# A change to a kernel

A Trainium2 kernel in raw Bass. Each change is traced through the code before it is run; then its result is given, and at the end why.

## The inputs

From the reference program:

~~~python
kernel_name = 'mk_recurrent_d1_jaxref_r8_4da4af'
~~~

The reference program's inputs, by name, type and shape:

~~~text
L0_attn_x: float32 [8, 512, 128]
L0_attn_Wkqv: float32 [4, 128, 384]
L0_attn_Wm1: float32 [4, 128, 256]
L0_attn_bm1: float32 [4, 256]
L0_attn_Wm2: float32 [4, 128, 128]
L0_attn_bm2: float32 [4, 128]
L0_attn_gn_g: float32 [4, 128]
L0_attn_gn_b: float32 [4, 128]
L0_attn_Wf1: float32 [4, 128, 256]
L0_attn_bf1: float32 [4, 256]
L0_attn_Wf2: float32 [4, 256, 128]
L0_attn_bf2: float32 [4, 128]
L0_attn_ln_g: float32 [4, 128]
L0_attn_ln_b: float32 [4, 128]
L0_ffn_gate_w: float32 [128, 8]
L0_ffn_w1: float32 [8, 128, 512]
L0_ffn_b1: float32 [8, 512]
L0_ffn_w2: float32 [8, 512, 128]
L0_ffn_b2: float32 [8, 128]
~~~

## The kernel

This version passes the check below. Parts that the changes do not touch are left out, as marked.

~~~python
import concourse.bass as bass
from concourse import mybir
from contextlib import ExitStack
def retention_moe_kernel(nc, x, Wkqv, Wm1, bm1, Wm2, bm2, gn_g, gn_b, Wf1, bf1, Wf2, bf2, ln_g, ln_b,
                         gate_w, w1, b1, w2, b2, row_floor, out):
    f32 = mybir.dt.float32
    i32 = mybir.dt.int32
    u32 = mybir.dt.uint32
    ALU = mybir.AluOpType
    ACT = mybir.ActivationFunctionType
    AX = mybir.AxisListType.X
    B, S, D = x.shape
    L = Wkqv.shape[0]
    E, FF = w1.shape[0], w1.shape[2]
    P = 128
    C = S // P
    KF = FF // P
    NT = B * C
    TOK = B * S
    SLOT_TILES = (TOK + E * (P - 1)) // P
    H1 = D + 1
    ROW = D + 2
    EPS = 1e-5
    TILE_LAG = 3
    TURN_TILES = SLOT_TILES // (L - 1)
    TILES = SLOT_TILES + TILE_LAG
    assert D == P and SLOT_TILES % (L - 1) == 0 and KF == C and TURN_TILES == 13
    x_slots = nc.dram_tensor("x_slots", [TILES * P, ROW], f32, kind="Internal").ap()
    y_rows = nc.dram_tensor("y_rows", [TOK + TILES * P, D], f32, kind="Internal").ap()
    ctx = ExitStack()
    with ctx:
        def sb(name, shape, dt=f32):
            return ctx.enter_context(nc.sbuf_tensor(name, shape, dt))
        def sem(name):
            return ctx.enter_context(nc.semaphore(name))
        pair = ctx.enter_context(nc.psum_tensor("pair", [P, 2, 512], f32))
        bank = {k: ctx.enter_context(nc.psum_tensor(f"bank{k}", [P, 512], f32)) for k in range(2, 8)}
# ... lines 38 to 43 left out
        moe_b1 = sb("moe_b1", [P, E, FF])
# ... lines 45 to 52 left out
        NPAR = 9
# ... lines 54 to 58 left out
        f1_l = sb("f1_l", [P, 2 * D])
# ... lines 60 to 65 left out
        before = sb("before", [P, P])
# ... lines 67 to 81 left out
        y_sb = sb("y_sb", [P, S])
        G_sb = sb("G_sb", [P, 2, S])
# ... lines 84 to 103 left out
        NROWS = 10 * L
# ... lines 105 to 112 left out
        TE = NT * E
# ... lines 114 to 141 left out
        xtT = sb("xtT", [P, P])
        h_in = sb("h_in", [P, FF])
# ... lines 144 to 166 left out
        pe_g, pe_a, pe_w2, pe_gn, pe_f1 = sem("pe_g"), sem("pe_a"), sem("pe_w2"), sem("pe_gn"), sem("pe_f1")
# ... lines 168 to 173 left out
        gn_done, y_done, G_done = sem("gn_done"), sem("y_done"), sem("G_done")
# ... lines 175 to 179 left out
        pe_xt, xtT_done, pe_h, hb_done, h_done = sem("pe_xt"), sem("xtT_done"), sem("pe_h"), sem("hb_done"), sem("h_done")
# ... lines 181 to 185 left out
        def need(eng, s, v):
            if not isinstance(v, int) or v > 0:
                eng.wait_ge(s, v)
        def alone(eng, s, v):
            eng.wait_ge(s, v)
            if not isinstance(v, int):
                eng.sem_inc(passed, 1)
        def steps(eng, step, turns, width, lag):
            for t in range(width):
                step(0, t)
            with eng.Fori(1, turns) as l:
                for t in range(width):
                    step(l, t)
            for t in range(lag):
                step(turns, t)
        def at(l, t, late, width, count):
            b, l = (t - late) % width, l + (t - late) // width
            if isinstance(l, int) and (l < 0 or l * width + b >= count):
                return None
            return l * width + b, b, l
        LB = L * B
        LAG = 3
        EARLY, LATE, LATER, LAST = range(4)
        TURNS = [[LATE] if t in (0, 3, 5) else [EARLY, LATE] for t in range(B)]
        assert sum(map(len, TURNS)) == TURN_TILES
        def turn(l, t, place):
            if isinstance(l, int) and (l == 0 or l >= L):
                if l == 0 and t == B - 1 and place != EARLY:
                    j = place - LATE
                    return j, TURN_TILES - TILE_LAG + j
                return None
            if place not in TURNS[t]:
                return None
            k = sum(map(len, TURNS[:t])) + TURNS[t].index(place)
            return (l - 1) * TURN_TILES + TILE_LAG + k, k
        def turns_before(l, t, place):
            if isinstance(l, int) and l == 0:
                return max(0, place - LATE) if t == B - 1 else 0
            if isinstance(l, int) and l >= L:
                return TILES
            k = sum(map(len, TURNS[:t])) + sum(p < place for p in TURNS[t])
            return (l - 1) * TURN_TILES + TILE_LAG + k
        def expert(eng, loaded, j, k, behind):
            if behind == TILE_LAG and k >= 2:
                return loaded[k - 2]
            e = eng.value_load(tile_e[0:1, bass.ds(j - behind, 1)], min_val=0, max_val=E - 1)
            if behind == 1:
                loaded[k] = e
            return e
        def first_turns(j):
            return isinstance(j, int) and j < TILE_LAG
        def buffer_of(k):
            return k % 4 if k < 12 else 4
        def used_before(l, k):
            return (l - 1) * (3 if k < 12 else 1) + (k // 4 if k < 12 else 0)
        @block.sync
        def _(sp):
            def load_x(b):
                sp.dma_start(x_sb[:, b * C:(b + 1) * C, :],
                             x[b].rearrange("(c p) d -> p c d", p=P)).then_inc(x_in[b], 16)
# ... lines 246 to 273 left out
            sp.wait_ge(filled_out, 32)
            sp.dma_start(moe_b1[:, :, :], b1.partition_broadcast(P)).then_inc(bias1_in, 16)
            sp.wait_ge(scattered, 16 * NT)
            def load_tile(j, k):
                if not isinstance(j, int):
                    alone(sp, pe_xt, j - TILE_LAG + 1)
                q = buffer_of(k)
                sp.dma_start(xt[q][:, :], x_slots[bass.ds(j * P, P), :]).then_inc(xt_in[q], 16)
            for j in range(TILE_LAG):
                load_tile(j, TURN_TILES - TILE_LAG + j)
# ... lines 284 to 289 left out
            for q in range(5):
                sp.wait_ge(yt_out[q], 16 * (1 + used_before(L, q if q < 4 else 12)))
            sp.wait_ge(pe_h, TILES - 1)
            for b in range(B):
# ... lines 294 to 301 left out
        def _(pool):
# ... lines 303 to 319 left out
            pool.iota(iota_e[:, :], pattern=[[1, E]], base=-E, channel_multiplier=0,
                      allow_small_or_imprecise_dtypes=True).then_inc(ids_made, 1)
            pool.iota(tile_at[:, :], pattern=[[1, TILES]], base=0, channel_multiplier=0,
                      allow_small_or_imprecise_dtypes=True).then_inc(ids_made, 1)
            pool.iota(filled[:, :], pattern=[[P, NT]], base=0, channel_multiplier=0,
                      allow_small_or_imprecise_dtypes=True).then_inc(ids_made, 1)
            def ln_pow(k, b):
                pool.wait_ge(ln_var, k + 1)
                pool.tensor_tensor(ln_rs[:, b % 2, :], ln_ve[:, b % 2, :], half_neg[:, :], ALU.pow)\
                    .then_inc(ln_rstd, 1)
# ... lines 330 to 332 left out
            def set_m(l):
                need(pool, pe_q, (l + 1) * B)
                pool.tensor_copy(m_l[:, :], next_m[:, l, :]).then_inc(m_set, 1)
            def set_w(l):
                need(pool, pe_a, l * B)
                need(pool, th_done, l * B)
                need(pool, gg_done, l * B)
                need(pool, act_done, l * B)
                pool.tensor_copy(par[:, GATE_B:VAL_B + 1], all_par[:, l, GATE_B:VAL_B + 1])
                pool.tensor_copy(w_l[:, :], all_w[:, l, :]).then_inc(w_set, 1)
            def set_w2(l):
                need(pool, pe_w2, l * B)
                need(pool, gn_affine, l * B)
                pool.tensor_copy(w2_l[:, :], all_w2[:, l, :])
                pool.tensor_copy(par[:, W2_B:GN_B + 1], all_par[:, l, W2_B:GN_B + 1]).then_inc(w2_set, 1)
            def set_f1(l):
                need(pool, G_done, l * B * 2)
                pool.tensor_copy(par[:, F_B:F_B + 2], all_par[:, l, F_B:F_B + 2])
                pool.tensor_copy(f1_l[:, :], all_f1[:, l, :]).then_inc(f1_set, 1)
            def set_f2(l):
                need(pool, pe_z, l * B)
                pool.tensor_copy(f2_l[:, :, :], all_f2[:, l, :, :]).then_inc(f2_set, 1)
            def set_ln(l):
                need(pool, hT_done, l * B)
                need(pool, htok_done, l * B)
                pool.tensor_copy(par[:, LN_G:LN_B + 1], all_par[:, l, LN_G:LN_B + 1])
                pool.tensor_copy(lg_l[:, :], all_lg[:, l, :])
                pool.tensor_copy(lb_l[:, :], all_lb[:, l, :]).then_inc(ln_set, 1)
# ... lines 361 to 365 left out
            pool.wait_ge(ln_in, 32)
            def scatter(first, last):
                for k in range(first, last):
                    pool.indirect_dma_start(x_slots[:, :], bass.IndirectOffsetOnAxis(ap=pos[:, k:k + 1], axis=0),
                                            xn[:, k, :], None).then_inc(scattered, 16)
            def step(l, t):
                first = isinstance(l, int) and l == 0
                ends = isinstance(l, int) and l == L
                if not ends and t in (1, 2):
                    (set_w2 if t == 1 else set_f2)(l)
                if w := at(l, t, 3, B, LB):
                    n, b, _ = w
                    if b == 0:
                        pool.wait_ge(ln_set, w[2] + 1)
                    pool.wait_ge(z_done, n + 1)
                    pool.tensor_tensor(hg[:, :, :], zhat[:, b % 2, :, :],
                                       lg_l[:, :].unsqueeze(1).broadcast_to([P, C, D]), ALU.mult)\
                        .then_inc(hg_done, 1)
                    pool.wait_ge(hg_done, n + 1)
                    pool.tensor_tensor(htok[:, b * C:(b + 1) * C, 0:D], hg[:, :, :],
                                       lb_l[:, :].unsqueeze(1).broadcast_to([P, C, D]), ALU.add)\
                        .then_inc(htok_done, 1)
                tile_rows(l, t, EARLY)
                if first and t >= 2:
                    if t == 2:
                        pool.wait_ge(route_done, 1)
                        pool.wait_ge(filled_out, 32)
                    scatter(NT * (t - 2) // (B - 2), NT * (t - 1) // (B - 2))
                if not ends and t in (0, 1, 2, B - 1):
                    {0: set_w, 1: set_f1, 2: set_ln, B - 1: set_m}[t](l)
                tile_rows(l, t, LATE)
                if w := at(l, t, 1, B, LB):
                    pool.wait_ge(gn_var, w[0] + 1)
                    pool.tensor_tensor(gn_rs[:, :], gn_ve[:, :], half_neg[:, 0:1], ALU.pow).then_inc(gn_rstd, 1)
                if w := at(l, t, 2, B, LB):
                    ln_pow(w[0] + B, w[1])
                if w := at(l, t, 1, B, LB):
                    n, b, _ = w
                    pool.wait_ge(gn_done, n + 1)
                    pool.tensor_tensor(y_sb[:, :], gn_sb[:, :], hT[:, b, :], ALU.add).then_inc(y_done, 1)
            def tile_rows(l, t, place):
                w = turn(l, t, place)
                if w is None or first_turns(w[0]):
                    return
                j, k = w
                q = buffer_of(k)
                pool.wait_ge(yt_out[q], 16 * (1 + used_before(l, k)))
                pool.tensor_copy(tile_ids[q][:, :], slot_ids[:, bass.ds(j - TILE_LAG, 1)]).then_inc(ids_set, 1)
                alone(pool, ids_set, j - TILE_LAG + 1)
                alone(pool, yt_done, j - TILE_LAG + 1)
                pool.indirect_dma_start(y_rows[:, :], bass.IndirectOffsetOnAxis(ap=tile_ids[q][:, :], axis=0),
                                        yt[q][:, :], None).then_inc(yt_out[q], 16)
            pool.tensor_copy(m_l[:, :], next_m[:, L - 1, :]).then_inc(m_set, 1)
            for t in range(B):
# ... lines 420 to 424 left out
            for q in range(5):
                pool.indirect_dma_start(y_rows[:, :], bass.IndirectOffsetOnAxis(ap=tile_ids[q][:, :], axis=0),
                                        yt[q][:, :], None).then_inc(yt_out[q], 16)
            pool.wait_ge(ids_in, 16)
            with pool.Fori(1, L) as l:
# ... lines 430 to 439 left out
            for b in range(B):
                pool.wait_ge(e_s, b + 1)
                pool.tensor_tensor(x_sb[:, b * C:(b + 1) * C, :], x_sb[:, b * C:(b + 1) * C, :],
                                   u_sb[:, :, :] if b % 2 else A_sb[:, :, :], ALU.add).then_inc(e_o, 1)
        @block.scalar
        def _(act):
# ... lines 446 to 449 left out
            def ln_apply(k, b, dst, src, done):
                act.wait_ge(ln_shift, k + 1)
                for c in range(C):
                    last = act.activation(dst(c), src(c), ACT.Identity, bias=ln_nb[:, b % 2, c:c + 1],
                                          scale=ln_rs[:, b % 2, c:c + 1])
                last.then_inc(done, 1)
            for b in range(B + 1):
                if b < L:
                    act.wait_ge(pe_wT, b + 1)
                    need(act, pe_prod, b - 1)
                    act.activation(wT_sb[b % 2], bank[2 + b % 2][:, 0:3 * D], ACT.Copy).then_inc(wT_done, 1)
                if b < B:
                    ln_apply(b, b, lambda c: xn[:, b * C + c, 0:D], lambda c: x_sb[:, b * C + c, :], xn_done)
                if b:
                    act.wait_ge(pe_xT, b)
                    act.activation(hT[:, b - 1, :], pair[:, (b - 1) % 2, :], ACT.Copy).then_inc(xT_done, 1)
            def tile_in(l, t, place):
                w = turn(l, t, place)
                if w is not None and not (isinstance(w[0], int) and w[0] < 2):
                    act.wait_ge(pe_hT, w[0] - 1)
                    act.activation(h_T[:, :], bank[4][:, :], ACT.Copy).then_inc(hT_copied, 1)
            def tile_gelu(l, t, place):
                w = turn(l, t, place)
                if w is not None and not (isinstance(w[0], int) and w[0] < 1):
                    act.wait_ge(hb_done, w[0])
                    act.activation(h_act[:, :], h_in[:, :], ACT.Gelu).then_inc(h_done, 1)
            def step(l, t):
                if w := at(l, t, 0, B, LB):
                    act.wait_ge(pe_q, w[0] + 1)
                    act.activation(q_sb[:, :], pair[:, 0, :], ACT.Copy).then_inc(q_done, 1)
                    if isinstance(l, int) and l == 0 and t == 0:
                        act.wait_ge(r_shift, 1)
                        act.activation(r_a[:, :, :], r_c[:, :, :], ACT.Exp).then_inc(r_exp, 1)
                if w := at(l, t, 3, B, LB):
                    n, b, _ = w
                    need(act, hg_done, n - 1)
                    ln_apply(n + B, b, lambda c: zhat[:, b % 2, c, :], lambda c: bank[7][:, c * D:(c + 1) * D], z_done)
                if w := at(l, t, 1, B, LB):
                    act.wait_ge(pe_g, w[0] + 1)
                    act.activation(th_sb[:, :], bank[3][:, :], ACT.Tanh, bias=par[:, GATE_B:GATE_B + 1],
                                   scale=0.5).then_inc(th_done, 1)
                    act.activation(gg_sb[:, :], bank[3][:, :], ACT.Identity, bias=par[:, GATE_B:GATE_B + 1],
                                   scale=0.5).then_inc(gg_done, 1)
                tile_in(l, t, EARLY)
                if w := at(l, t, 3, B, LB):
                    n, b, _ = w
                    act.wait_ge(pe_zT, n + 1)
                    if b == 0:
                        act.wait_ge(ln_set, w[2] + 1)
                    act.activation(hT[:, b, :], pair[:, 1, :], ACT.Identity, bias=par[:, LN_B:LN_B + 1],
                                   scale=par[:, LN_G:LN_G + 1]).then_inc(hT_done, 1)
                tile_gelu(l, t, EARLY)
                if w := at(l, t, 2, B, LB):
                    for k in range(2):
                        act.wait_ge(pe_f1, w[0] * 2 + k + 1)
                        act.activation(G_sb[:, k, :], bank[4 - k][:, :], ACT.Gelu,
                                       bias=par[:, F_B + k:F_B + k + 1]).then_inc(G_done, 1)
                for place in (LATE, LATER, LAST):
                    tile_in(l, t, place)
                    if place == LATE and (w := at(l, t, 0, B, LB)):
                        act.wait_ge(pe_uT, w[0] + 1)
                        act.activation(uT_sb[:, :], bank[2][:, :], ACT.Copy).then_inc(uT_done, 1)
                    if place == LATE and (w := at(l, t, 1, B, LB)):
                        act.wait_ge(gn_affine, w[0] + 1)
                        act.activation(gn_sb[:, :], bank[6][:, :], ACT.Identity, bias=gn_bi[:, :],
                                       scale=gn_sc[:, :]).then_inc(gn_done, 1)
                    tile_gelu(l, t, place)
            steps(act, step, L, B, LAG)
            for b in range(B):
                act.wait_ge(y_in[b], 16)
                need(act, e_s, b - 1)
                if b == 0:
                    act.wait_ge(e_half, 1)
                for c in range(C):
                    k = b * C + c
                    last = act.activation((th_sb if b % 2 else gg_sb)[:, c * D:(c + 1) * D],
                                          y_tok[:, b, c * D:(c + 1) * D], ACT.Tanh, scale=half_w[:, k:k + 1])
                last.then_inc(e_th, 1)
        @block.vector
        def _(dve):
            loaded = {}
            def ln_stats(k, b, src):
                for c in range(C):
                    last = dve.bn_stats(ln_st[:, b % 2, c, :], src(c))
                last.then_inc(ln_chain, 1)
                alone(dve, ln_chain, 2 * k + 1)
                for c in range(C):
                    last = dve.bn_aggr(ln_mv[:, b % 2, c, :], ln_st[:, b % 2, c, :])
                last.then_inc(ln_chain, 1)
                dve.wait_ge(ln_chain, 2 * k + 2)
                dve.tensor_scalar(ln_ve[:, b % 2, :], ln_mv[:, b % 2, :, 1], EPS, None, ALU.add)\
                    .then_inc(ln_var, 1)
            def ln_shifts(k, b):
                dve.wait_ge(ln_rstd, k + 1)
                dve.scalar_tensor_tensor(ln_nb[:, b % 2, :], ln_mv[:, b % 2, :, 0], -1.0, ln_rs[:, b % 2, :],
                                         ALU.mult, ALU.mult).then_inc(ln_shift, 1)
            bm1T = rowsT[:, R_BM1:R_BM1 + 2 * L].rearrange("p (l k) -> p l k", k=2)
            bf1T = rowsT[:, R_BF1:R_BF1 + 2 * L].rearrange("p (l k) -> p l k", k=2)
            def products(l):
                dve.wait_ge(pe_prod, l + 1)
                src = bank[4 + l % 2]
                dve.tensor_copy(next_m[:, (l - 1) % L, :], src[:, 0:D])
                dve.tensor_copy(all_w[:, l, :], src[:, D:3 * D])
                dve.tensor_tensor(all_par[:, l, F_B:F_B + 2], bf1T[:, l, :], src[:, 3 * D:3 * D + 2],
                                  ALU.subtract).then_inc(prod_done, 1)
            for b in range(B + 1):
# ... lines 556 to 561 left out
                if b == 1:
                    dve.wait_ge(pe_rows, 1)
                    dve.tensor_copy(rowsT[:, :], bank[6][:, 0:NROWS]).then_inc(rows_done, 1)
                    dve.wait_ge(rows_done, 1)
                    dve.tensor_scalar(all_par[:, :, GATE_B], bm1T[:, :, 1], 0.5, None, ALU.mult)
                    dve.tensor_copy(all_par[:, :, VAL_B], bm1T[:, :, 0])
                    dve.tensor_copy(all_par[:, :, W2_B], rowsT[:, R_BM2:R_BM2 + L])
                    dve.tensor_copy(all_par[:, :, GN_G], rowsT[:, R_GG:R_GG + L])
                    dve.tensor_tensor(all_par[:, :, GN_B], rowsT[:, R_GB:R_GB + L], rowsT[:, R_BF2:R_BF2 + L],
                                      ALU.add)
                    dve.tensor_copy(all_par[:, :, LN_G], rowsT[:, R_LG:R_LG + L])
                    dve.tensor_copy(all_par[:, :, LN_B], rowsT[:, R_LB:R_LB + L]).then_inc(par_done, 1)
# ... lines 574 to 576 left out
            def chain(inst):
                inst.then_inc(r_step, 1)
                done[0] += 1
                dve.wait_ge(r_step, done[0])
            def over_e(v):
                return v.unsqueeze(2).broadcast_to([P, NT, E])
            def over_t(v):
                return v.unsqueeze(1).broadcast_to([P, NT, E])
            def choose():
                dve.wait_ge(ids_made, 4)
# ... lines 587 to 595 left out
                dve.wait_ge(r_exp, 1)
                chain(dve.tensor_reduce(r_sum[:, :], r_a[:, :, :], AX, ALU.add))
                chain(dve.reciprocal(weight[:, :], r_sum[:, :]))
                dve.tensor_scalar(half_w[:, :], weight[:, :], 0.5, None, ALU.mult).then_inc(e_half, 1)
            def place():
                dve.wait_ge(pe_prefix, 1)
                prefix = bank[5][:, 0:TE].rearrange("p (t e) -> p t e", e=E)
                total = bank[5][:, TE:2 * TE].rearrange("p (t e) -> p t e", e=E)
                chain(dve.tensor_copy(r_tot[:, :, :], total.rearrange("p t e -> p e t")))
                chain(dve.tensor_tensor_scan(r_cum[:, :, :].rearrange("p e t -> p (e t)"), ones[:, 0:TE],
                                             r_tot[:, :, :].rearrange("p e t -> p (e t)"), 0.0, ALU.mult, ALU.add))
                chain(dve.memset(r_prev[:, :], 0.0))
                chain(dve.tensor_copy(r_prev[:, 1:E], r_cum[:, 0:E - 1, NT - 1]))
                chain(dve.tensor_tensor(r_n[:, :], r_cum[:, :, NT - 1], r_prev[:, :], ALU.subtract))
                chain(dve.tensor_tensor(r_k[:, :, :], r_n[:, :].unsqueeze(2).broadcast_to([P, E, NT]),
                                        filled[:, :].unsqueeze(1).broadcast_to([P, E, NT]), ALU.is_gt))
                chain(dve.tensor_reduce(r_nt[:, :], r_k[:, :, :], AX, ALU.add))
                chain(dve.tensor_tensor_scan(r_end[:, :], ones[:, 0:E], r_nt[:, :], 0.0, ALU.mult, ALU.add))
                chain(dve.tensor_tensor(r_base[:, :], r_end[:, :], r_nt[:, :], ALU.subtract))
                chain(dve.scalar_tensor_tensor(r_base[:, :], r_base[:, :], float(P), r_prev[:, :], ALU.mult, ALU.subtract))
                chain(dve.tensor_tensor(r_lg[:, :, :], r_cum[:, :, :].rearrange("p e t -> p t e"), total, ALU.subtract))
                chain(dve.tensor_tensor(r_lg[:, :, :], r_lg[:, :, :], prefix, ALU.add))
                chain(dve.tensor_tensor(r_lg[:, :, :], r_lg[:, :, :], over_t(r_base[:, :]), ALU.add))
                chain(dve.tensor_tensor(r_lg[:, :, :], r_lg[:, :, :], r_oh[:, :, :], ALU.mult))
                chain(dve.tensor_reduce(posf[:, :], r_lg[:, :, :], AX, ALU.add))
                chain(dve.tensor_copy(pos[:, :], posf[:, :]))
                chain(dve.tensor_tensor(r_te[:, :, :], tile_at[:, :].unsqueeze(2).broadcast_to([P, TILES, E]),
                                        r_end[:, :].unsqueeze(1).broadcast_to([P, TILES, E]), ALU.is_ge))
                chain(dve.tensor_reduce(tile_ef[:, :], r_te[:, :, :], AX, ALU.add))
                dve.tensor_scalar(tile_e[:, :], tile_ef[:, :], float(E - 1), None, ALU.min).then_inc(route_done, 1)
            u_pair = pair[:, :, 0:2 * H1].rearrange("p k (c w) -> p k c w", c=2)
            def step(l, t):
                if w := at(l, t, 0, B, LB):
                    n, b, _ = w
                    dve.wait_ge(pe_S, n + 1)
                    dve.tensor_copy(S_sb[:, 0, :], pair[:, 1, 0:H1]).then_inc(S_part, 1)
                    for c in range(1, C - 1):
                        dve.wait_ge(S_part, n * (C - 2) + c)
                        dve.tensor_tensor(S_sb[:, c, :], pair[:, 1, c * H1:(c + 1) * H1], S_sb[:, c - 1, :], ALU.add)\
                            .then_inc(S_part if c < C - 2 else S_done, 1)
                tile_out(l, t, EARLY)
                if w := at(l, t, 0, B, LB):
                    n, b, _ = w
                    dve.wait_ge(pe_A, n + 1)
                    dve.tensor_tensor(A_sb[:, :, :], pair[:, 0, :].rearrange("p (c i) -> p c i", c=C),
                                      causal[:, :].unsqueeze(1).broadcast_to([P, C, P]), ALU.mult)\
                        .then_inc(A_done, 1)
                if w := at(l, t, 1, B, LB):
                    n, b, _ = w
                    dve.wait_ge(gg_done, n + 1)
                    dve.wait_ge(th_done, n + 1)
                    dve.scalar_tensor_tensor(gate_t[:, :], th_sb[:, :], 1.0, gg_sb[:, :], ALU.add, ALU.mult)\
                        .then_inc(gt_done, 1)
                    dve.wait_ge(gt_done, n + 1)
                    dve.wait_ge(pe_a, n + 1)
                    dve.scalar_tensor_tensor(act_sb[:, :], bank[2][:, :], par[:, VAL_B:VAL_B + 1], gate_t[:, :],
                                             ALU.add, ALU.mult).then_inc(act_done, 1)
                tile_hidden(l, t, EARLY)
                if w := at(l, t, 0, B, LB):
                    n, b, _ = w
# ... lines 656 to 668 left out
                if w := at(l, t, 1, B, LB):
                    n, b, _ = w
                    dve.wait_ge(pe_w2, n + 1)
                    if b == 0:
                        dve.wait_ge(w2_set, w[2] + 1)
                    dve.bn_stats(gs_st[:, :], bank[6][:, :]).then_inc(gs_chain, 1)
                    alone(dve, gs_chain, n * 3 + 1)
                    dve.bn_aggr(gs_mv[:, :], gs_st[:, :]).then_inc(gs_chain, 1)
                    dve.wait_ge(gs_chain, n * 3 + 2)
                    dve.tensor_tensor(gs[:, 0:1], gs_mv[:, 0:1], par[:, W2_B:W2_B + 1], ALU.add).then_inc(gs_chain, 1)
                    dve.wait_ge(gs_chain, n * 3 + 3)
                    dve.scalar_tensor_tensor(gs[:, 1:2], gs[:, 0:1], gs[:, 0:1], gs_mv[:, 1:2], ALU.mult, ALU.add)\
                        .then_inc(gs_done, 1)
                for place_ in (LATE, LATER, LAST):
                    tile_out(l, t, place_)
                    if place_ == LATE and (w := at(l, t, 1, B, LB)):
                        n, b, _ = w
                        dve.wait_ge(pe_gn, n + 1)
                        dve.tensor_copy(gn_m[:, :], bank[3][:, 0:2]).then_inc(gn_chain, 1)
                        dve.wait_ge(gn_chain, n * 4 + 1)
                        dve.scalar_tensor_tensor(gn_nv[:, :], gn_m[:, 0:1], gn_m[:, 0:1], gn_m[:, 1:2],
                                                 ALU.mult, ALU.subtract).then_inc(gn_chain, 1)
                        dve.wait_ge(gn_chain, n * 4 + 2)
                        dve.tensor_scalar(gn_ve[:, :], gn_nv[:, :], -1.0, EPS, ALU.mult, ALU.add).then_inc(gn_var, 1)
                    if place_ == LATE and (w := at(l, t, 2, B, LB)):
                        dve.wait_ge(pe_z, w[0] + 1)
                        ln_stats(w[0] + B, w[1], lambda c: bank[7][:, c * D:(c + 1) * D])
                    if place_ == LATE and (w := at(l, t, 1, B, LB)):
                        n, b, _ = w
                        dve.wait_ge(gn_rstd, n + 1)
# ... lines 699 to 702 left out
                        dve.scalar_tensor_tensor(gn_bi[:, :], gn_d[:, :], gn_sc[:, :], par[:, GN_B:GN_B + 1],
                                                 ALU.mult, ALU.add).then_inc(gn_affine, 1)
                    tile_hidden(l, t, place_)
                    if place_ == LATE and (w := at(l, t, 2, B, LB)):
                        ln_shifts(w[0] + B, w[1])
                if isinstance(l, int) and l == 0 and t < 2:
                    (choose, place)[t]()
            def tile_out(l, t, place_):
                w = turn(l, t, place_)
                if w is None or first_turns(w[0]):
                    return
                j, k = w
                q = buffer_of(k)
                e = expert(dve, loaded, j, k, TILE_LAG)
                bias = moe_b2[:, bass.ds(e, 1), :].rearrange("p a f -> p (a f)")
                dve.wait_ge(yt_out[q], 16 * (1 + used_before(l, k)))
                dve.wait_ge(pe_y, j - TILE_LAG + 1)
                dve.tensor_tensor(yt[q][:, :], bank[5][:, 0:D], bias, ALU.add).then_inc(yt_done, 1)
            def tile_hidden(l, t, place_):
                w = turn(l, t, place_)
                if w is None:
                    return
                j, k = w
                if not (isinstance(j, int) and j < 1):
                    e = expert(dve, loaded, j, k, 1)
                    bias = moe_b1[:, bass.ds(e, 1), :].rearrange("p a f -> p (a f)")
                    if isinstance(j, int) and j == 1:
                        dve.wait_ge(experts_in, 48)
                        dve.wait_ge(bias1_in, 16)
                    need(dve, h_done, j - 1)
                    dve.wait_ge(pe_h, j)
                    dve.tensor_tensor(h_in[:, :], bank[5][:, :], bias, ALU.add).then_inc(hb_done, 1)
                dve.wait_ge(pe_xt, j + 1)
                dve.tensor_copy(xtT[:, :], bank[4][:, 0:P]).then_inc(xtT_done, 1)
            steps(dve, step, L, B, LAG)
            for b in range(B):
                dve.wait_ge(e_th, b + 1)
                f = (th_sb if b % 2 else gg_sb)
                dve.scalar_tensor_tensor(f[:, :], f[:, :], 1.0, y_tok[:, b, :], ALU.add, ALU.mult).then_inc(e_t, 1)
                dve.wait_ge(e_t, b + 1)
                dve.wait_ge(e_sw, b + 1)
                need(dve, e_o, b - 1)
                dve.tensor_tensor((u_sb if b % 2 else A_sb)[:, :, :], f[:, :].rearrange("p (c d) -> p c d", c=C),
                                  sw[:, b * C:(b + 1) * C, 0:D], ALU.mult).then_inc(e_s, 1)
        @block.tensor
        def _(pe):
            mm = nc.tensor.matmul
            loaded = {}
            pe.wait_ge(const_made, 6)
            pe.wait_ge(rows_in, 16 * 8)
            pe.transpose(bank[6][:, 0:NROWS], rows[:, :], ident[0:NROWS, 0:NROWS]).then_inc(pe_rows, 1)
            def weights_T(l):
                need(pe, wT_done, l - 1)
                for j, part in enumerate((1, 0, 2)):
                    last = pe.transpose(bank[2 + l % 2][:, j * D:(j + 1) * D],
                                        wkqv_sb[:, l, part * D:(part + 1) * D], ident[:, :])
                last.then_inc(pe_wT, 1)
            def products(l):
                pe.wait_ge(wT_done, l + 1)
                need(pe, prod_done, l - 1)
                dst, src = bank[4 + l % 2], wT_sb[l % 2]
                mm(dst[:, 0:D], src[:, 0:D], src[:, D:2 * D], start=True, stop=True)
                mm(dst[:, D:3 * D], src[:, 2 * D:3 * D], wm1_sb[:, l, :], start=True, stop=True)
                for k in range(2):
                    last = mm(dst[:, 3 * D + k:3 * D + k + 1], all_f1[:, l, k * D:(k + 1) * D],
                              rowsT[:, R_BF2 + l:R_BF2 + l + 1], start=True, stop=True)
                last.then_inc(pe_prod, 1)
            for b in range(B + 1):
# ... lines 771 to 786 left out
                if b:
# ... lines 788 to 790 left out
                    for c in range(C):
                        k = (b - 1) * C + c
                        last = mm(bank[7][:, k * E:(k + 1) * E], hT[:, b - 1, c * P:(c + 1) * P], gate_sb[:, :],
                                  start=True, stop=True)
                    last.then_inc(pe_gate, 1)
            pe.wait_ge(col_made, 2)
            pe.wait_ge(prod_done, L)
            def tile_back(l, t, place, gelu_read):
                w = turn(l, t, place)
                if w is None:
                    return
                j, k = w
                if not first_turns(j):
                    e = expert(pe, loaded, j, k, TILE_LAG)
                    of_e = [moe_w2[:, bass.ds(e, 1), i, :].rearrange("p a d -> p (a d)") for i in range(KF)]
                    pe.wait_ge(hT_copied, j - 2)
                    pe.wait_ge(hb_done, j - 1)
                    for i in range(KF):
                        last = mm(bank[5][:, 0:D], h_T[:, i * P:(i + 1) * P], of_e[i],
                                  start=i == 0, stop=i == KF - 1)
                    last.then_inc(pe_y, 1)
                if not (isinstance(j, int) and j < 2):
                    pe.wait_ge(h_done, j - 1)
                    pe.wait_ge(xtT_done, j)
                    pe.wait_ge(G_done, gelu_read)
                    for i in range(KF):
                        last = pe.transpose(bank[4][:, i * P:(i + 1) * P], h_act[:, i * P:(i + 1) * P], ident[:, :])
                    last.then_inc(pe_hT, 1)
            def tile_front(l, t, place, gelu_read):
                w = turn(l, t, place)
                if w is None:
                    return
                j, k = w
                if not (isinstance(j, int) and j < 1):
                    e = expert(pe, loaded, j, k, 1)
                    of_e = moe_w1[:, bass.ds(e, 1), :].rearrange("p a f -> p (a f)")
                    if isinstance(j, int) and j == 1:
                        pe.wait_ge(experts_in, 48)
                    pe.wait_ge(xtT_done, j)
                    if isinstance(j, int):
                        need(pe, hb_done, j - 1)
                    need(pe, yt_done, j - 2)
                    mm(bank[5][:, :], xtT[:, :], of_e,
                       start=True, stop=True).then_inc(pe_h, 1)
                q = buffer_of(k)
                before_l = used_before(l, k) + (1 if q >= 2 else 0) if not isinstance(l, int) else 0
                pe.wait_ge(xt_in[q], 16 * (before_l + 1))
                need(pe, hT_copied, j - 1)
                pe.wait_ge(G_done, gelu_read)
                pe.transpose(bank[4][:, 0:P], xt[q][:, 0:D], ident[:, :]).then_inc(pe_xt, 1)
            def step(l, t):
                first = isinstance(l, int) and l == 0
                if w := at(l, t, 0, B, LB):
                    n, b, _ = w
                    tok = (lambda c: xn[:, b * C + c, 0:H1]) if first else (lambda c: htok[:, b * C + c, :])
                    if not first:
                        pe.wait_ge(htok_done, n - B + 1)
                        pe.wait_ge(hT_done, n - B + 1)
                    need(pe, u_done, n)
                    for c in range(C - 1):
                        last = mm(pair[:, 1, c * H1:(c + 1) * H1], tok(c)[:, 0:D], tok(c), start=True, stop=True)
                    last.then_inc(pe_S, 1)
                    if b == 0:
                        pe.wait_ge(m_set, w[2] + 1)
                    mm(pair[:, 0, :], m_l[:, :], hT[:, b, :], start=True, stop=True).then_inc(pe_q, 1)
                if w := at(l, t, 1, B, LB):
                    n, b, _ = w
                    pe.wait_ge(uT_done, n + 1)
                    if b == 0:
                        pe.wait_ge(w_set, w[2] + 1)
                    need(pe, gn_chain, 4 * n - 3)
                    mm(bank[3][:, :], w_l[:, D:2 * D], uT_sb[:, :], start=True, stop=True).then_inc(pe_g, 1)
                    mm(bank[2][:, :], w_l[:, 0:D], uT_sb[:, :], start=True, stop=True).then_inc(pe_a, 1)
                n2 = l * B + t - 2
                tile_back(l, t, EARLY, n2 * 2 - 1)
                if w := at(l, t, 0, B, LB):
                    n, b, _ = w
                    pe.wait_ge(q_done, n + 1)
                    for c in range(C):
                        at_c = slice(c * P, (c + 1) * P)
                        last = mm(pair[:, 0, at_c], hT[:, b, at_c], q_sb[:, at_c], start=True, stop=True)
                    last.then_inc(pe_A, 1)
                tile_front(l, t, EARLY, n2 * 2 - 1)
                if w := at(l, t, 3, B, LB):
                    n, b, _ = w
                    pe.wait_ge(z_done, n + 1)
                    need(pe, S_done, n + LAG + 1 if not (isinstance(n, int) and n + LAG >= LB) else LB)
                    need(pe, u_done, n + LAG if not (isinstance(n, int) and n + LAG >= LB) else LB)
                    for c in range(C):
                        last = pe.transpose(pair[:, 1, c * P:(c + 1) * P], zhat[:, b % 2, c, :], ident[:, :])
                    last.then_inc(pe_zT, 1)
                if w := at(l, t, 2, B, LB):
                    n, b, _ = w
                    pe.wait_ge(y_done, n + 1)
                    if b == 0:
                        pe.wait_ge(f1_set, w[2] + 1)
                    need(pe, xtT_done, turns_before(l, t, LATE))
                    need(pe, G_done, 2 * n - 1)
                    need(pe, gg_done, n + 2 if not (isinstance(n, int) and n + 2 > LB) else LB)
                    for k in range(2):
                        mm(bank[4 - k][:, :], f1_l[:, k * D:(k + 1) * D], y_sb[:, :], start=True, stop=True)\
                            .then_inc(pe_f1, 1)
                if w := at(l, t, 0, B, LB):
                    n, b, _ = w
                    tok = (lambda c: xn[:, b * C + c, 0:H1]) if first else (lambda c: htok[:, b * C + c, :])
                    pe.wait_ge(A_done, n + 1)
                    pe.wait_ge(S_done, n + 1)
                    need(pe, hT_done, n - LAG + 1)
                    for c in range(C):
                        dst = pair[:, c // 2, (c % 2) * H1:(c % 2 + 1) * H1]
                        last = mm(dst, A_sb[:, c, :], tok(c), start=True, stop=c == 0)
                        if c:
                            last = mm(dst, q_sb[:, c * P:(c + 1) * P], S_sb[:, c - 1, :], start=False, stop=True)
                    last.then_inc(pe_u, 1)
                if w := at(l, t, 1, B, LB):
                    n, b, _ = w
                    pe.wait_ge(act_done, n + 1)
                    if b == 0:
                        pe.wait_ge(w2_set, w[2] + 1)
                    need(pe, gn_done, n)
                    mm(bank[6][:, :], w2_l[:, :], act_sb[:, :], start=True, stop=True).then_inc(pe_w2, 1)
                tile_back(l, t, LATE, n2 * 2 + 1)
                if w := at(l, t, 2, B, LB):
                    n, b, _ = w
                    need(pe, z_done, n)
                    pe.wait_ge(G_done, 2 * n + 2)
                    if b == 0:
                        pe.wait_ge(f2_set, w[2] + 1)
                    for c in range(C):
                        at_c = slice(c * P, (c + 1) * P)
                        mm(bank[7][:, at_c], y_sb[:, at_c], ident[:, :], start=True, stop=False, is_transpose=True)
                        for k in range(2):
                            last = mm(bank[7][:, at_c], G_sb[:, k, at_c], f2_l[:, k, :], start=False, stop=k == 1)
                    last.then_inc(pe_z, 1)
                if w := at(l, t, 1, B, LB):
                    n, b, _ = w
                    pe.wait_ge(gs_done, n + 1)
                    need(pe, G_done, 2 * n)
                    pe.wait_ge(gg_done, n + 1)
                    mm(bank[3][:, 0:2], mean_of[:, :], gs[:, :], start=True, stop=True).then_inc(pe_gn, 1)
                tile_front(l, t, LATE, n2 * 2 + 1)
                if w := at(l, t, 0, B, LB):
                    n, b, _ = w
                    pe.wait_ge(u_done, n + 1)
                    need(pe, act_done, n)
                    for c in range(C):
                        last = pe.transpose(bank[2][:, c * P:(c + 1) * P], u_sb[:, c, :], ident[:, :])
                    last.then_inc(pe_uT, 1)
                for place in (LATER, LAST):
                    tile_back(l, t, place, n2 * 2 + 1)
                    tile_front(l, t, place, n2 * 2 + 1)
                if isinstance(l, int) and l == 0 and t == 0:
                    pe.wait_ge(r_shift, 2)
                    oh = r_oh[:, :, :].rearrange("p t e -> p (t e)")
                    mm(bank[5][:, 0:TE], before[:, :], oh, start=True, stop=True)
                    mm(bank[5][:, TE:2 * TE], ones[:, 0:P], oh, start=True, stop=True).then_inc(pe_prefix, 1)
                if isinstance(l, int) and l == 0 and t == B - 2:
                    pe.wait_ge(route_done, 1)
            steps(pe, step, L, B, LAG)
_INS = ['L0_attn_x', 'L0_attn_Wkqv', 'L0_attn_Wm1', 'L0_attn_bm1', 'L0_attn_Wm2', 'L0_attn_bm2', 'L0_attn_gn_g',
        'L0_attn_gn_b', 'L0_attn_Wf1', 'L0_attn_bf1', 'L0_attn_Wf2', 'L0_attn_bf2', 'L0_attn_ln_g', 'L0_attn_ln_b',
        'L0_ffn_gate_w', 'L0_ffn_w1', 'L0_ffn_b1', 'L0_ffn_w2', 'L0_ffn_b2']
def kernel(**inputs):
# ... lines 954 to 959 left out
    for name in _INS:
        a = np.ascontiguousarray(inputs[name])
        arrays[f"in_{name}"] = a
        args.append(nc.dram_tensor(f"in_{name}", a.shape, mb.dt.from_np(a.dtype), kind="ExternalInput").ap())
    B, S, D = inputs['L0_attn_x'].shape
    i = np.arange(S, dtype=np.float32).reshape(S // 128, 128).T
    arrays["row_floor"] = np.ascontiguousarray(np.sqrt(np.float32(D)) * (1 + np.sqrt(i))).astype(np.float32)
    args.append(nc.dram_tensor("row_floor", arrays["row_floor"].shape, mb.dt.float32, kind="ExternalInput").ap())
    out = nc.dram_tensor("out", (B, S, D), mb.dt.float32, kind="ExternalOutput").ap()
    retention_moe_kernel(nc, *args, out)
    r = run_bass_kernel_spmd(nc, [arrays], core_ids=[0])
    return r.results[0]["out"]
~~~

## The check

Each version is built for the chip and then run in the instruction-level simulator with its race detector on. The run must end, and the outputs must be finite and agree with the reference within bounds. A version can fail by a data race, a semaphore race, a deadlock, NaN or inf, wrong values, a read of memory that it has not written, or a refusal by the build. The simulator fills memory that was never written with NaN and refuses most reads of bytes that still belong to an earlier tile. The race detector takes semaphore waits and drains, with what follows from them, as order. Queue order serves between TensorE's matmuls and transposes, except in the row-tile case below; on another engine it does not order a compute instruction's write after an earlier compute instruction's read, whatever the distance. It also counts as data races, when nothing orders them, two engines on one PSUM bank and 32-partition quadrant, reads included; two matmuls from different row tiles of one tiling mode into one bank and quadrant; and two Pool instructions in which different Q7 cores both read or both write the same 16 partitions, the cores being counted from each operand's start partition. A wait on an engine's compute instruction covers its earlier compute instructions. Most reads of SBUF or PSUM bytes last written under another tensor's name are refused, padding included.

## Change 1, to the kernel above

~~~diff
--- before.py
+++ after.py
@@ -468,18 +468,23 @@
                 if w is not None and not (isinstance(w[0], int) and w[0] < 2):
                     act.wait_ge(pe_hT, w[0] - 1)
                     act.activation(h_T[:, :], bank[4][:, :], ACT.Copy).then_inc(hT_copied, 1)
-            def tile_gelu(l, t, place):
-                w = turn(l, t, place)
+            def tile_gelu(w):
                 if w is not None and not (isinstance(w[0], int) and w[0] < 1):
                     act.wait_ge(hb_done, w[0])
                     act.activation(h_act[:, :], h_in[:, :], ACT.Gelu).then_inc(h_done, 1)
+            def last_turn(l, t):
+                if isinstance(l, int) and (l == 0 or t > 0):
+                    return None
+                return turn(l, t - 1, LATE) if t else ((l - 1) * TURN_TILES + TILE_LAG - 1, TURN_TILES - 1)
             def step(l, t):
+                first = isinstance(l, int) and l == 0
                 if w := at(l, t, 0, B, LB):
                     act.wait_ge(pe_q, w[0] + 1)
                     act.activation(q_sb[:, :], pair[:, 0, :], ACT.Copy).then_inc(q_done, 1)
                     if isinstance(l, int) and l == 0 and t == 0:
                         act.wait_ge(r_shift, 1)
                         act.activation(r_a[:, :, :], r_c[:, :, :], ACT.Exp).then_inc(r_exp, 1)
+                tile_gelu(last_turn(l, t))
                 if w := at(l, t, 3, B, LB):
                     n, b, _ = w
                     need(act, hg_done, n - 1)
@@ -498,11 +503,11 @@
                         act.wait_ge(ln_set, w[2] + 1)
                     act.activation(hT[:, b, :], pair[:, 1, :], ACT.Identity, bias=par[:, LN_B:LN_B + 1],
                                    scale=par[:, LN_G:LN_G + 1]).then_inc(hT_done, 1)
-                tile_gelu(l, t, EARLY)
+                tile_gelu(turn(l, t, EARLY))
                 if w := at(l, t, 2, B, LB):
                     for k in range(2):
                         act.wait_ge(pe_f1, w[0] * 2 + k + 1)
-                        act.activation(G_sb[:, k, :], bank[4 - k][:, :], ACT.Gelu,
+                        act.activation(G_sb[:, k, :], bank[3 + k][:, :], ACT.Gelu,
                                        bias=par[:, F_B + k:F_B + k + 1]).then_inc(G_done, 1)
                 for place in (LATE, LATER, LAST):
                     tile_in(l, t, place)
@@ -513,7 +518,8 @@
                         act.wait_ge(gn_affine, w[0] + 1)
                         act.activation(gn_sb[:, :], bank[6][:, :], ACT.Identity, bias=gn_bi[:, :],
                                        scale=gn_sc[:, :]).then_inc(gn_done, 1)
-                    tile_gelu(l, t, place)
+                    if first and place < LAST:
+                        tile_gelu(turn(l, t, place))
             steps(act, step, L, B, LAG)
             for b in range(B):
                 act.wait_ge(y_in[b], 16)
@@ -634,6 +640,7 @@
                         dve.tensor_tensor(S_sb[:, c, :], pair[:, 1, c * H1:(c + 1) * H1], S_sb[:, c - 1, :], ALU.add)\
                             .then_inc(S_part if c < C - 2 else S_done, 1)
                 tile_out(l, t, EARLY)
+                tile_expert(l, t, EARLY)
                 if w := at(l, t, 0, B, LB):
                     n, b, _ = w
                     dve.wait_ge(pe_A, n + 1)
@@ -681,6 +688,7 @@
                         .then_inc(gs_done, 1)
                 for place_ in (LATE, LATER, LAST):
                     tile_out(l, t, place_)
+                    tile_expert(l, t, place_)
                     if place_ == LATE and (w := at(l, t, 1, B, LB)):
                         n, b, _ = w
                         dve.wait_ge(pe_gn, n + 1)
@@ -718,22 +726,25 @@
                 dve.wait_ge(yt_out[q], 16 * (1 + used_before(l, k)))
                 dve.wait_ge(pe_y, j - TILE_LAG + 1)
                 dve.tensor_tensor(yt[q][:, :], bank[5][:, 0:D], bias, ALU.add).then_inc(yt_done, 1)
+            def tile_expert(l, t, place_):
+                w = turn(l, t, place_)
+                if w is not None and not (isinstance(w[0], int) and w[0] < 1):
+                    expert(dve, loaded, w[0], w[1], 1)
             def tile_hidden(l, t, place_):
                 w = turn(l, t, place_)
                 if w is None:
                     return
                 j, k = w
+                dve.wait_ge(pe_xt, j + 1)
+                dve.tensor_copy(xtT[:, :], bank[4][:, 0:P]).then_inc(xtT_done, 1)
                 if not (isinstance(j, int) and j < 1):
-                    e = expert(dve, loaded, j, k, 1)
-                    bias = moe_b1[:, bass.ds(e, 1), :].rearrange("p a f -> p (a f)")
                     if isinstance(j, int) and j == 1:
                         dve.wait_ge(experts_in, 48)
                         dve.wait_ge(bias1_in, 16)
                     need(dve, h_done, j - 1)
                     dve.wait_ge(pe_h, j)
-                    dve.tensor_tensor(h_in[:, :], bank[5][:, :], bias, ALU.add).then_inc(hb_done, 1)
-                dve.wait_ge(pe_xt, j + 1)
-                dve.tensor_copy(xtT[:, :], bank[4][:, 0:P]).then_inc(xtT_done, 1)
+                    dve.tensor_tensor(h_in[:, :], bank[5][:, :], moe_b1[:, bass.ds(loaded[k], 1), :]
+                                      .rearrange("p a f -> p (a f)"), ALU.add).then_inc(hb_done, 1)
             steps(dve, step, L, B, LAG)
             for b in range(B):
                 dve.wait_ge(e_th, b + 1)
@@ -884,11 +895,12 @@
                     pe.wait_ge(y_done, n + 1)
                     if b == 0:
                         pe.wait_ge(f1_set, w[2] + 1)
-                    need(pe, xtT_done, turns_before(l, t, LATE))
-                    need(pe, G_done, 2 * n - 1)
                     need(pe, gg_done, n + 2 if not (isinstance(n, int) and n + 2 > LB) else LB)
+                    need(pe, G_done, 2 * n)
                     for k in range(2):
-                        mm(bank[4 - k][:, :], f1_l[:, k * D:(k + 1) * D], y_sb[:, :], start=True, stop=True)\
+                        if k == 1:
+                            need(pe, xtT_done, turns_before(l, t, LATE))
+                        mm(bank[3 + k][:, :], f1_l[:, k * D:(k + 1) * D], y_sb[:, :], start=True, stop=True)\
                             .then_inc(pe_f1, 1)
                 if w := at(l, t, 0, B, LB):
                     n, b, _ = w
~~~

### Trace

1. The hunks, in order.
 - ACT `tile_gelu` now takes a turn tuple. A new `last_turn(l, t)` defers LATE gelus of layers l ≥ 1, and the LAST one of l = 0, to the next step, just after the `q_sb` copy. It touches `h_in`, `h_act`, `hb_done`, `h_done`.
 - ACT `G_sb` now reads `bank[3 + k]` instead of `bank[4 - k]`: k=0 reads bank3, k=1 reads bank4.
 - ACT runs the in-place gelu in the LATE loop only for `first and place < LAST`.
 - DVE gets `tile_expert`, which does the register load of the expert earlier.
 - DVE `tile_hidden` copies `xtT` first, then adds the bias into `h_in` from `loaded[k]`.
 - PE f1 writes `bank[3 + k]`. Its wait on G_done goes from `2 * n - 1` to `2 * n`, and the `xtT_done` wait moves in front of k=1 only.

2. Sizes. TURNS sums to 13 with single turns at t = 0, 3, 5, so B = 8: 3·1 + 5·2 = 13. The turn index k runs t0: 0; t1: 1,2; t2: 3,4; t3: 5; t4: 6,7; t5: 8; t6: 9,10; t7: 11,12. In l = 0, t = 7 gives j = 0, 1, 2 at LATE, LATER, LAST. At l = 1, t = 0, LATE gives j = 3.

3. Are all gelus still issued once? At l = 0, LATE has j = 0, which `w[0] < 1` skips; LATER gives j = 1; LAST is suppressed. At l = 1, t = 0, `last_turn` gives (l-1)·13+2 = 2. At t = 1 it gives the LATE turn of t = 0, j = 3; EARLY t = 1 gives j = 4; t = 2 starts with j = 5. At the int l = L, t = 0 gives the final tile TILES-1, and t > 0 gives None. The sequence 1, 2, 3, ... has no gap.

4. Does deferring the gelu deadlock? PE `tile_back(j)` EARLY waits `h_done, j - 1`. ACT issues that gelu after the `q_sb` copy, which needs only `pe_q`, and PE raises `pe_q` before that `tile_back`. The gelu needs `hb_done`, which DVE raises in the previous step's LATE hidden from the `pe_h` of that step's `tile_front`. No arrow returns to a later instruction.

5. DVE reorder: the `xtT` write after the read. The matmul of `tile_front(j)` reads `xtT`, and the copy waits `pe_xt, j + 1`, whose transpose follows that matmul on PE. A wait on it covers the matmul.

6. Was `xtT_done` carrying the order of `hb`? Formerly count j of `xtT_done` implied hb(j-1) had read bank5; now the copy precedes the add. For dynamic j, `tile_front` waits no `hb_done`, but `tile_back(j)`, earlier in the same step, has `pe.wait_ge(hb_done, j - 1)`. For int j the front has `need(pe, hb_done, j - 1)`. The bank5 write stays ordered.

7. `h_in` and `h_act`. The add keeps `need(dve, h_done, j - 1)`, so gelu(j-1) has read `h_in`. Gelu(j) overwrites `h_act` after `hb_done` j, hence after `pe_h` j, which PE issues after the `tile_back(j)` transposes that read `h_act`. Both are closed.

8. Expert registers. `tile_expert` fills `loaded[k]` before `tile_hidden` at the same place for every j ≥ 1. `tile_out` uses `loaded[k - 2]`, which is tile (j-2)-1 = j-3, filled within the same layer trip. For k = 0, 1 it loads directly. `tile_e` is written at l = 0, t = 1; PE waits `route_done` at the end of t = 6, and DVE waits `pe_S` in t = 7, so the write precedes the load.

9. Bank3 under the new f1. At step (l, t) the sample is n = 8l+t-2. k=0 writes bank3 after `gg_done` n+2, which follows `th_sb`'s read on ACT. The `gn_m` read of sample n comes before `y_done` n+1, through the `gn_var`, `gn_rstd` and `gn_done` chain. The later `pe_gn` matmul on bank3 waits `G_done, 2 * n` with its own n one larger, so both G reads are done. Bank3 holds.

10. Bank4 before f1 k=1. The preceding front transpose into bank4 is read by `xtT`, which the moved `need(pe, xtT_done, turns_before(l, t, LATE))` covers. The previous sample's bank4 G read is count 2n, and the new wait asks 2n. Closed.

11. Bank4 after f1 k=1. Does the next PE write wait for the right G? `tile_back(l, t, LATE, n2 * 2 + 1)` is unchanged. With n2 = n, it waits G_done ≥ 2n+1. In the old layout the bank4 read was k=0, the increment numbered 2n+1, so the wait fitted. Now k=0 reads bank3, and the bank4 read is k=1, increment 2n+2.
 - At l = 1, t = 0: n2 = 6, the wait is 13, and the bank4 read raises 14.
 - PE then issues `pe.transpose(bank[4][:, i * P:(i + 1) * P], ...)`, which overwrites all 512 columns that `act.activation(G_sb[:, 1, :], bank[4]...)` reads.

12. Can another wait cover that read? For j = 3, `h_done` 2 is the gelu at the start of ACT's step, before G. `hT_copied` 1 and `hb_done` 2 come from l = 0. `xtT_done` 3 is a DVE copy from l = 0. `act_done` rests on `th_done` and `gg_done`, issued before G on ACT. `gn_done, n` is the preceding step's. ACT's next instruction after G is `tile_in` LATE, which waits on the `pe_hT` that this very `tile_back` raises, so no later ACT increment can help. `pe.wait_ge(G_done, 2 * n + 2)` stands in the z block, after the LATE `tile_back`. DVE's partly left-out `u` lines are not visible, but no printed path leads from increment 14 to PE before this write.

13. The other gelu_read uses. EARLY asks 2·n2-1 where bank4 now needs 2·n2; the z block of the preceding step already waited that count. `tile_front` LATE comes after the z wait of the same step, so it is covered. In l = 0, t = 7, `tile_back` at j = 0 and 1 writes nothing, and LAST (j = 2) follows z. The first exposed trip is therefore l = 1, t = 0, repeated at the LATE turns thereafter.

14. The Trainium skill's PSUM page says that TensorE writing and ScalarE reading one bank and quadrant at once is a collision, and that the hardware does not arbitrate. Here all four quadrants of bank4 are involved, and even the bytes coincide.

15. Weighing. Gelu deferral, the DVE reorder, registers and bank3 close. The stale G_done count at LATE `tile_back` leaves PE's write of bank4 unordered after ACT's second G read. Timing may often let the read finish first, so values could survive, but the detector needs an ordering wait and the printed code gives none. The forecast is a data race on PSUM bank4 in the first loop trip, l = 1, t = 0.

Verdict before the run: it fails with a data race (chance of passing: 5 in 100).

### Result

The version failed with a data race.

~~~text
PsumBankConflict: PSUM bank conflict (core 0): PE WRITE(bank4) and the earlier Activation READ(bank4) both use PSUM bank 4, partitions 0-31, and nothing orders them: the earlier instruction is Activation instruction #140 and engine PE is only synchronized with Activation instructions through #139.
Prior Instruction I-1235 : ACT Activation wait:S[pe_f1]>=R[Activation_tmp_1232] out=[dt.float32@G_sb_set+512:[[1024, 128], [1, 512]]] in=[dt.float32@bank4_set:[[512, 128], [1, 512]], dt.float32@par_set+6:[[9, 128], [1, 1]], 1, 0] func=ActivationFunctionType.Gelu  update:S[G_done]++1
Current Instruction I-4363 :  PE Matmult wait:S[G_done]>=R[PE_tmp_4360] out=[dt.float32@bank4_set:[[512, 128], [1, 128]]] in=[dt.float32@ident_set:[[128, 128], [1, 128]], dt.float32@h_act_set:[[512, 128], [1, 128]]] start_tensor_calc=True stop_tensor_calc=True is_transpose=True tile_size=(128, 128) tile_position=(0, 0) 
~~~

## Trying a fix

Step 11 already found this fault. I-1235 is the G read of `bank[4]`, Activation #140; I-4363 is the LATE `tile_back` transpose, whose G_done wait reaches only #139. The repair must count the second G: `n2 * 2 + 2` there, and one more at each sibling `gelu_read`, step 13's stale counts included.

~~~diff
--- before.py
+++ after.py
@@ -874,5 +874,5 @@
                     mm(bank[2][:, :], w_l[:, 0:D], uT_sb[:, :], start=True, stop=True).then_inc(pe_a, 1)
                 n2 = l * B + t - 2
-                tile_back(l, t, EARLY, n2 * 2 - 1)
+                tile_back(l, t, EARLY, n2 * 2)
                 if w := at(l, t, 0, B, LB):
                     n, b, _ = w
@@ -882,5 +882,5 @@
                         last = mm(pair[:, 0, at_c], hT[:, b, at_c], q_sb[:, at_c], start=True, stop=True)
                     last.then_inc(pe_A, 1)
-                tile_front(l, t, EARLY, n2 * 2 - 1)
+                tile_front(l, t, EARLY, n2 * 2)
                 if w := at(l, t, 3, B, LB):
                     n, b, _ = w
@@ -922,5 +922,5 @@
                     need(pe, gn_done, n)
                     mm(bank[6][:, :], w2_l[:, :], act_sb[:, :], start=True, stop=True).then_inc(pe_w2, 1)
-                tile_back(l, t, LATE, n2 * 2 + 1)
+                tile_back(l, t, LATE, n2 * 2 + 2)
                 if w := at(l, t, 2, B, LB):
                     n, b, _ = w
@@ -941,5 +941,5 @@
                     pe.wait_ge(gg_done, n + 1)
                     mm(bank[3][:, 0:2], mean_of[:, :], gs[:, :], start=True, stop=True).then_inc(pe_gn, 1)
-                tile_front(l, t, LATE, n2 * 2 + 1)
+                tile_front(l, t, LATE, n2 * 2 + 2)
                 if w := at(l, t, 0, B, LB):
                     n, b, _ = w
@@ -950,6 +950,6 @@
                     last.then_inc(pe_uT, 1)
                 for place in (LATER, LAST):
-                    tile_back(l, t, place, n2 * 2 + 1)
-                    tile_front(l, t, place, n2 * 2 + 1)
+                    tile_back(l, t, place, n2 * 2 + 2)
+                    tile_front(l, t, place, n2 * 2 + 2)
                 if isinstance(l, int) and l == 0 and t == 0:
                     pe.wait_ge(r_shift, 2)
~~~

At l = 1, t = 0 the wait becomes 14, the increment of the `bank[4]` read. ACT raises it before `tile_in` LATE, and both f1 matmuls precede the wait on PE, so no cycle forms; the z block asks the same count anyway. EARLY counts were already reached in the preceding step. The remaining risk is a second fault among the deferred gelus or the reordered `xtT` copy, though their printed waits close. Chance of passing: 88 in 100.

The patched version passed the check.

The run confirms that waiting for the second G read at the LATE `tile_back` clears the conflict with the bank swap kept; it was not run on a chip. The patch is a cure. The LATE transposes give up their overlap with that read. The other five counts add no order, since a z-block wait already covers each, and no run tested any hunk alone. The printed code shows no further place to mend.

## Why change 1 failed

The deciding rule is in the Trainium skill's PSUM page: a TensorE write and a ScalarE read of one bank and quadrant need an order, and the hardware does not arbitrate.

Before the change k=0 read bank4, so `n2 * 2 + 1` at LATE and `n2 * 2 - 1` at EARLY were the exact numbers of the reads that they guarded.

On a chip an overlap would raise an error and the read could return wrong data; not run.

The trace in hindsight. The forecast was right. Step 11 decided it. Step 12 ruled out the other waits, resting in part on the left-out `u` lines of DVE; the message settles that doubt, since it finds nothing that orders the two instructions. Step 13 rightly cleared the EARLY calls and the later LATE `tile_front`, both covered by the z block's wait.

The patched version also bears out, for this check, that the deferred gelu, the DVE reorder and bank3 are in order, since it keeps those edits.

To carry over. When a change swaps which PSUM bank each of two counted reads uses, recompute every semaphore count that stood for the read of one bank, including counts passed as arguments to helpers the diff leaves alone, and check whether a stronger wait precedes each use.
